# A change to a kernel

A Trainium2 kernel in raw Bass. Each change is traced through the code before it is run; then its result is given, and at the end why.

## The inputs

From the reference program:

~~~python
kernel_name = 'mk_flamingo_gated_d2_seqx_r4_71dd19'
~~~

The reference program's inputs, by name, type and shape:

~~~text
x: float32 [32, 256, 256]
ctx_1024: float32 [32, 256, 256]
g_xattn: float32 [2]
g_ffn: float32 [2]
L0_xattn_wq: float32 [256, 256]
L0_xattn_wk: float32 [256, 256]
L0_xattn_wv: float32 [256, 256]
L0_xattn_wo: float32 [256, 256]
L0_ffn_fast_b: float32 [16, 16]
L0_ffn_w_fc: float32 [1024, 256]
L0_ffn_w_proj: float32 [256, 1024]
L0_ffn_u: float32 [1024, 16]
L0_ffn_v: float32 [16, 256]
L0_ffn_gate: float32 []
L1_ffn_w1: float32 [1024, 256]
L1_ffn_b1: float32 [1024]
L1_ffn_w2: float32 [256, 1024]
L1_ffn_b2: float32 [256]
~~~

## The kernel

This version passes the check below. Parts that the changes do not touch are left out, as marked.

~~~python
from contextlib import ExitStack
import numpy as np
import concourse.bass as bass
from concourse import mybir
F32 = mybir.dt.float32
BF16 = mybir.dt.bfloat16
F16 = mybir.dt.float16
F32R = mybir.dt.float32r
I32 = mybir.dt.int32
ALU = mybir.AluOpType
ACT = mybir.ActivationFunctionType
AX = mybir.AxisListType
P = 128
NB, S, D = 32, 256, 256
NH, DH = 16, 16
F = 1024
RANK = 16
T = S // P
C = D // P
FT = F // P
EPS = 1e-5
BIG = 3.0e38
MAGIC = 12582912.0
RSQRT_SEED = float(0x5F3759DF)
HPG = 4
NG = NH // HPG
HW = P // HPG
NPAIR = 8
Q_PARTS = [0, 1, 0, 1, 2, 0]
K_PARTS = [0, 0, 1, 1, 0, 2]
MAXROW = DH * len(Q_PARTS)
ROWS = 8
NCH = S // ROWS
NBLK = 4
BW = S // NBLK
NSTEP = NCH + NBLK - 1
ND = 4
LEFT = 1024.0
class Batch:
    def __init__(self, half, p):
        self.half, self.p = half, p
        self.n = 2 * half + p
    def off(self, k):
        k += self.p
        return Batch(self.half + k // 2, k % 2)
def done(eng, sem, count, most, tick=None):
    if isinstance(count, int):
        if count <= 0:
            return
        count = min(count, most)
        eng.wait_ge(sem, count)
        return
    eng.wait_ge(sem, count)
    if tick is not None:
        eng.sem_inc(tick, 1)
class Chain:
    def __init__(self, eng, sem):
        self.eng, self.sem, self.base, self.n = eng, sem, 0, 0
    def tick(self, ins):
        self.n += 1
        ins.then_inc(self.sem, 1)
    def link(self, ins):
        self.tick(ins)
        self.hold()
    def hold(self):
        self.eng.wait_ge(self.sem, self.base + self.n)
    def tick_event(self):
        self.n += 1
        self.eng.sem_inc(self.sem, 1)
def newton_rsqrt(v, ch, x, y, a):
    ch.link(v.tensor_scalar(y.bitcast(I32), x.bitcast(I32), -0.5, RSQRT_SEED, ALU.mult, ALU.add))
    for _ in range(3):
        ch.link(v.scalar_tensor_tensor(a, y, -0.5, y, ALU.mult, ALU.mult))
        ch.link(v.tensor_tensor(a, a, x, ALU.mult))
        ch.link(v.scalar_tensor_tensor(y, a, 1.5, y, ALU.add, ALU.mult))
def attention_phase(nc, io, scr):
    with ExitStack() as ctx:
        def sb(name, shape, dt=F32):
            return ctx.enter_context(nc.sbuf_tensor(name, shape, dt))
        def sem(name):
            return ctx.enter_context(nc.semaphore(name))
# ... lines 82 to 121 left out
        s1 = [ctx.enter_context(nc.psum_tensor(f"s1_{r}", [P, T, S], F32)) for r in range(2)]
        s2 = [ctx.enter_context(nc.psum_tensor(f"s2_{r}", [P, T, S], F32)) for r in range(2)]
        oacc = ctx.enter_context(nc.psum_tensor("oacc", [P, 2, S], F32))
        wb = [ctx.enter_context(nc.psum_tensor(f"wb{r}", [P, 2, S], F32)) for r in range(3)]
        (B_TURN_X, B_KEYS, B_TURN_ON, B_PROJ, B_OUT, B_QUERIES, B_VALUES, B_TURN_Y, B_XH2, B_PRODUCTS, B_NORMS,
         B_TURN_O0, B_FC0, B_FC1, B_FC2, B_MAX, B_FC3, B_TURN_O1) = (wb[u % 3] for u in range(18))
        B_FC, B_TURN_O = (B_FC0, B_FC1, B_FC2, B_FC3), (B_TURN_O0, B_TURN_O1)
        names = ["xhat_t", "q_mm", "k_mm", "v_mm", "max_t", "o_t", "on_t", "wo_mm", "xh2_t",
                 "fc_mm", "pr_mm", "y_t", "bb_mm", "ab_mm", "s1_mm", "s2_mm", "av_mm",
                 "xT_cp", "qh_cp", "kh_cp", "vw_cp", "onT_cp", "x2T_cp", "x2_low", "low_mm", "low_cp", "low_low", "relu", "expd", "o_cp", "yT_cp", "bb_cp",
                 "dist", "aa_sum",
                 "ln1", "q_rem", "k_rem", "maxed", "max_split", "normed", "x1_res", "ln2", "x2_res", "ln3",
# ... lines 134 to 140 left out
        NQ = len(K_PARTS) + len(Q_PARTS)
# ... lines 142 to 162 left out
        def there(b):
            return not isinstance(b.n, int) or 0 <= b.n < NB
        @block.sync
        def _(sp):
            def w(s, count, most=NB):
                done(sp, e[s] if isinstance(s, str) else s, count, most, e["sp_tick"])
            def load_x(b):
                w("ln1", b.n - 1)
                sp.dma_start(xin[b.p][:], x_d[b.n].rearrange(tok, p=P)).then_inc(x_in[b.p], 16)
            def load_res(b):
                w("x1_res", b.n - 1)
                sp.dma_start(xres[b.p][:], x_d[b.n].rearrange(tok, p=P)).then_inc(xr_in[b.p], 16)
            def load_ctx(b):
                w("aa_sum", T * (b.n - 1), T * NB)
                sp.dma_start(cin[b.p][:], c_d[b.n].rearrange(tok, p=P)).then_inc(c_in[b.p], 16)
            def load_ctx_turned(b):
                w("v_mm", b.n - 1)
                sp.dma_start(cT[b.p][:], ct_d[b.n].rearrange(feat, p=P)).then_inc(cT_in[b.p], 16)
            def load_ctx_products(b):
                w("ab_mm", b.n - 1)
                sp.dma_start(cD[b.p][:], ct_d[b.n].rearrange(feat, p=P)).then_inc(cD_in[b.p], 16)
            def parts_out(b, parts, made, out, dram):
                w(made, b.n + 1)
                for half in range(2):
                    w(kq_in[1 - b.p][half], 16 * NQ * (b.off(-1).half + 1), 16 * NQ * NB)
                sp.dma_start(dram.rearrange("a (m p) t -> p (a m) t", p=P),
                             parts[:].rearrange("p a m t -> p (a m) t")).then_inc(e[out], 16)
            def stack_in(b, half, out, dram, st, order):
                w("s2_mm", NH * (b.n - 2) + NH // 2 * (half + 1), NH * NB)
                w(out, 16 * (b.n + 1), 16 * NB)
                heads = slice(NH // 2 * half, NH // 2 * (half + 1))
                for blk, part in enumerate(order):
                    sp.dma_start(st[b.p][DH * blk:DH * blk + DH, heads, :],
                                 dram[part].rearrange("(h r) t -> r h t", r=DH)[:, heads, :])\
                        .then_inc(kq_in[b.p][half], 16)
            def max_rows(b):
                w("max_split", b.n + 1)
                w("s2_mm", NH * (b.n - 1), NH * NB)
                for part in range(2):
                    sp.dma_start(qst[b.p][MAXROW + part:MAXROW + part + 1, :, :].rearrange("o h (a t) -> o (h a) t", t=P),
                                 nsp[:, part:part + 1, :].rearrange("m o t -> m o t")).then_inc(e["max_in"], 16)
            def store_x2(b):
                w("x2_res", b.n + 1)
                sp.dma_start(scr["x2"][b.n].rearrange(tok, p=P), x2[:]).then_inc(e["x2_out"], 16)
            def store_d(b):
                w("dist", b.n + 1)
                for t in range(T):
                    sp.dma_start(scr["d"].rearrange("k b (t p) c -> p t b k c", p=P)[:, t, b.n, :, :],
                                 dd[:, t, :].rearrange("p (k c) -> p k c", c=BW)).then_inc(e["d_out"], 16)
            def iteration(i):
                s, a, ct, x, z, y = i.off(1), i.off(2), i.off(3), i.off(4), i.off(-1), i.off(-2)
                if there(s):
                    stack_in(s, 1, "k_out", scr["k"], kst, K_PARTS)
                    stack_in(s, 1, "q_out", scr["q"], qst, Q_PARTS)
                if there(x):
                    load_x(x)
                if there(i):
                    load_res(i)
                    load_ctx(i)
                if there(z):
                    load_ctx_products(z)
                if there(a):
                    parts_out(a, kp, "k_parts", "k_out", scr["k"])
                if there(y):
                    store_x2(y)
                if there(ct):
                    load_ctx_turned(ct)
                if there(a):
                    parts_out(a, qp, "q_parts", "q_out", scr["q"])
                    stack_in(a, 0, "k_out", scr["k"], kst, K_PARTS)
                if there(y):
                    store_d(y)
                if there(a):
                    stack_in(a, 0, "q_out", scr["q"], qst, Q_PARTS)
                if there(s):
                    max_rows(s)
# ... lines 239 to 242 left out
        def _(pe):
            def w(s, count, most=NB):
                done(pe, e[s] if isinstance(s, str) else s, count, most)
            def transposes(dst, src):
                for c in range(C):
                    for t in range(T):
                        last = pe.transpose(dst[:, c, t * P:t * P + P], src[:, t, c * P:c * P + P], ident[:])
                return last
            def project(bank, wt, src, s):
                for m in range(C):
                    for c in range(C):
                        last = pe.matmul(bank[:, m, :], wt[:, c, m * P:m * P + P], src[:, c, :],
                                         start=(c == 0), stop=(c == C - 1))
                last.then_inc(e[s], 1)
            def turn_x(b):
                w("ln1", b.n + 1)
                w("max_split", b.n - 1), w("xT_cp", b.n)
                transposes(B_TURN_X, xhat).then_inc(e["xhat_t"], 1)
            def keys(b):
                w(cT_in[b.p], 16 * (b.half + 1), 16 * NB)
                w("relu", 4 * (b.n - 3), 4 * NB), w("kh_cp", b.n), w("k_rem", b.n)
                project(B_KEYS, wkT, cT[b.p], "k_mm")
            def turn_on(b):
                w("normed", 2 * (b.n + 1), 2 * NB)
                transposes(B_TURN_ON, on).then_inc(e["on_t"], 1)
            def proj(b, t):
                if t == 0:
                    w("sq_low", 4 * (b.n + 1), 4 * NB)
                    w("xT_cp", b.n + 5), w("max_split", b.n + 3)
                for f in range(FT):
                    pe.matmul(B_PROJ[:, t, :], r2l[:, f, t * P:t * P + P], wprT[:, f, :], start=(f == 0), stop=False)
                    last = pe.matmul(B_PROJ[:, t, :], r2h[:, f, t * P:t * P + P], wprT[:, f, :],
                                     start=False, stop=(f == FT - 1))
                if t == T - 1:
                    last.then_inc(e["pr_mm"], 1)
            def out_proj(b):
                w("onT_cp", b.n + 1)
                w("kh_cp", b.n + 4), w("k_rem", b.n + 4), w("relu", 4 * b.n, 4 * NB)
                for t in range(T):
                    for c in range(C):
                        last = pe.matmul(B_OUT[:, t, :], onT[:, c, t * P:t * P + P], woT[:, c, :],
                                         start=(c == 0), stop=(c == C - 1))
                last.then_inc(e["wo_mm"], 1)
            def queries(b):
                w("xT_cp", b.n + 1)
                w("onT_cp", b.n - 2), w("qh_cp", b.n), w("q_rem", b.n)
                project(B_QUERIES, wqT, xT, "q_mm")
            def values_proj(b):
                w("x2_res", b.n - 2)
                w(cT_in[b.p], 16 * (b.half + 1), 16 * NB)
                for t in range(T):
                    for c in range(C):
                        last = pe.matmul(B_VALUES[:, t, :], cT[b.p][:, c, t * P:t * P + P], wvT[:, c, :],
                                         start=(c == 0), stop=(c == C - 1))
                last.then_inc(e["v_mm"], 1)
            def scores1(b, lo, hi):
                for h in range(lo, hi):
                    w("maxed", NH * b.n + h - 1, NH * NB)
                    if h % (NH // 2) == 0:
                        half = h // (NH // 2)
                        w(kq_in[b.p][half], 16 * NQ * (b.half + 1), 16 * NQ * NB)
                    for t in range(T):
                        last = pe.matmul(s1[h % 2][:, t, :], qst[b.p][0:MAXROW, h, t * P:t * P + P],
                                         kst[b.p][0:MAXROW, h, :], start=True, stop=True)
                    last.then_inc(e["s1_mm"], 1)
            def max_transpose(b):
                w("maxed", NH * (b.n + 1), NH * NB)
                w("relu", 4 * (b.n - 2) + 1, 4 * NB), w("vw_cp", b.n + 1)
                pe.transpose(B_MAX[0:2 * NH, 0, 0:P], nmax[:], ident[:]).then_inc(e["max_t"], 1)
            def scores2(b, lo, hi):
                for h in range(lo, hi):
                    w("expd", NH * b.n + h - 1, NH * NB)
                    if h == 0:
                        w("max_in", 32 * (b.n + 1), 32 * NB)
                    for t in range(T):
                        last = pe.matmul(s2[h % 2][:, t, :], kst[b.p][:, h, t * P:t * P + P], qst[b.p][:, h, :],
                                         start=True, stop=True)
                    last.then_inc(e["s2_mm"], 1)
            def values(b, g):
                w("expd", NH * b.n + HPG * (g + 1), NH * NB)
                if g == 0:
                    w("vw_cp", b.n + 1)
                w("o_cp", NG * b.n + g, NG * NB)
                for t in range(T):
                    for j in range(HPG):
                        last = pe.matmul(oacc[HW * j:HW * j + HW, g % 2, :], vw[b.p][:, t, HPG * g + j, :],
                                         pt[(HPG * g + j) % (2 * HPG)][:, t, :],
                                         start=(t == 0), stop=(t == T - 1))
                last.then_inc(e["av_mm"], 1)
            def turn_o(b, half):
                w("o_cp", NG * b.n + 2 * half + 2, NG * NB)
                if half == 0:
                    w("x2T_cp", b.n), w("x2_low", b.n), w("qh_cp", b.n + 3), w("q_rem", b.n + 3)
                else:
                    w("relu", 4 * (b.n - 1) + 3, 4 * NB), w("normed", 2 * b.n + 1, 2 * NB)
                for g in range(2):
                    for t in range(T):
                        last = pe.transpose(B_TURN_O[half][:, t, g * P:g * P + P],
                                            osb[:, 2 * half + g, t * P:t * P + P], ident[:])
                last.then_inc(e["o_t"], 1)
            def turn_y(b):
                w("ln3", b.n + 1)
                w("x1_res", b.n + 2)
                transposes(B_TURN_Y, yn).then_inc(e["y_t"], 1)
            def turn_xh2(b):
                w("ln2", b.n + 1)
                w("qh_cp", b.n + 4), w("q_rem", b.n + 4)
                transposes(B_XH2, xh2).then_inc(e["xh2_t"], 1)
            def products(b):
                w("yT_cp", b.n + 1), w(cD_in[b.p], 16 * (b.half + 1), 16 * NB)
                w("vw_cp", b.n + 4)
                for t in range(T):
                    for c in range(C):
                        last = pe.matmul(B_PRODUCTS[:, t, :], cD[b.p][:, c, t * P:t * P + P], yT[:, c, :],
                                         start=(c == 0), stop=(c == C - 1))
                last.then_inc(e["ab_mm"], 1)
            def row_norms(b):
                w("y_sq", b.n + 1)
                for c in range(C):
                    last = pe.matmul(B_NORMS[:, 0, :], ones[:], ysq[:, c, :], start=(c == 0), stop=(c == C - 1))
                last.then_inc(e["bb_mm"], 1)
            def low_rank(b):
                w("x2T_cp", b.n + 1), w("x2_low", b.n + 1)
                w("x1_res", b.n + 1), w("low_low", b.n)
                for c in range(C):
                    pe.matmul(B_NORMS[:, 1, :], low1[:, c, :], x2h[:, c, :], start=(c == 0), stop=False)
                    last = pe.matmul(B_NORMS[:, 1, :], low1[:, c, :], x2l[:, c, :], start=False, stop=(c == C - 1))
                last.then_inc(e["low_mm"], 1)
            def fc(b, k):
                if k == 0:
                    w("x2T_cp", b.n + 1), w("x2_low", b.n + 1), w("low_low", b.n + 1), w("low_cp", b.n + 1)
                    w("d_part", b.n), w("vw_cp", b.n + 3)
                elif k == 1:
                    w("bb_cp", b.n)
                elif k == 2:
                    w("normed", 2 * (b.n + 1) + 1, 2 * NB)
                else:
                    w("relu", 4 * b.n + 2, 4 * NB)
                for j in range(2):
                    f = 2 * k + j
                    for c in range(C):
                        pe.matmul(B_FC[k][:, j, :], wfcT[:, c, f * P:f * P + P], x2l[:, c, :], start=(c == 0), stop=False)
                        pe.matmul(B_FC[k][:, j, :], wfcT[:, c, f * P:f * P + P], x2h[:, c, :], start=False, stop=False)
                    last = pe.matmul(B_FC[k][:, j, :], low2[:, f * P:f * P + P], lowt[:], start=False, stop=True)
                last.then_inc(e["fc_mm"], 1)
            def iteration(i):
                s, a, z, y = i.off(1), i.off(2), i.off(-1), i.off(-2)
                if there(a):
                    turn_x(a)
                    keys(a)
                if there(z):
                    turn_on(z)
                if there(s):
                    scores1(s, 0, 2)
                if there(y):
                    proj(y, 0)
                if there(s):
                    scores1(s, 2, 4)
                if there(i):
                    scores2(i, 0, 2)
                if there(y):
                    proj(y, 1)
                if there(s):
                    scores1(s, 4, 6)
                if there(i):
                    scores2(i, 2, 4)
                if there(z):
                    out_proj(z)
                if there(a):
                    queries(a)
                if there(i):
                    values(i, 0)
                    scores2(i, 4, 6)
                if there(s):
                    values_proj(s)
                    scores1(s, 6, 8)
                if there(i):
                    scores2(i, 6, 8)
                    values(i, 1)
                if there(y):
                    turn_y(y)
                if there(z):
                    turn_xh2(z)
                if there(y):
                    products(y)
                    row_norms(y)
                if there(z):
                    low_rank(z)
                if there(i):
                    scores2(i, 8, 10)
                if there(s):
                    scores1(s, 8, 10)
                if there(i):
                    turn_o(i, 0)
                if there(z):
                    fc(z, 0)
                if there(i):
                    scores2(i, 10, 12)
                if there(s):
                    scores1(s, 10, 12)
                if there(z):
                    fc(z, 1)
                if there(i):
                    scores2(i, 12, 14)
                if there(s):
                    scores1(s, 12, 14)
                if there(i):
                    values(i, 2)
                    scores2(i, 14, 16)
                if there(s):
                    scores1(s, 14, 16)
                if there(z):
                    fc(z, 2)
                if there(i):
                    values(i, 3)
                if there(s):
                    max_transpose(s)
                if there(z):
                    fc(z, 3)
                if there(i):
                    turn_o(i, 1)
            run(iteration, pe)
        @block.scalar
        def _(act):
            def w(s, count, most=NB):
                done(act, e[s] if isinstance(s, str) else s, count, most)
            def xT_copy(b):
                w("xhat_t", b.n + 1), w("q_mm", b.n)
                act.activation(xT[:], B_TURN_X[:], ACT.Copy).then_inc(e["xT_cp"], 1)
            def kh_copy(b):
                w("k_mm", b.n + 1), w("k_out", 16 * b.n, 16 * NB)
                act.activation(kp[:, 0, :, :], B_KEYS[:], ACT.Copy).then_inc(e["kh_cp"], 1)
            def qh_copy(b):
                w("q_mm", b.n + 1), w("q_out", 16 * b.n, 16 * NB)
                act.activation(qp[:, 0, :, :], B_QUERIES[:], ACT.Copy, scale=1.0 / 16).then_inc(e["qh_cp"], 1)
            def middle_part(b, rem, r, parts, s):
                w(rem, b.n + 1)
                act.activation(parts[:, 1, :, :], r[:], ACT.Copy).then_inc(e[s], 1)
            def onT_copy(b):
                w("on_t", b.n + 1), w("wo_mm", b.n)
                act.activation(onT[:], B_TURN_ON[:], ACT.Copy).then_inc(e["onT_cp"], 1)
            def values_copy(b):
                w("v_mm", b.n + 1), w("av_mm", NG * (b.n - 1), NG * NB)
                for t in range(T):
                    last = act.activation(vw[b.p][:, t, :, 0:DH], B_VALUES[:, t, :].rearrange("p (h m) -> p h m", m=DH),
                                          ACT.Copy)
                last.then_inc(e["vw_cp"], 1)
            def exps(b, lo, hi):
                for h in range(lo, hi):
                    w("s2_mm", NH * b.n + h + 1, NH * NB)
                    w("av_mm", NG * b.n + h // HPG - 1, NG * NB)
                    act.activation(pt[h % (2 * HPG)][:], s2[h % 2][:], ACT.Exp).then_inc(e["expd"], 1)
            def copy_group(b, g):
                w("av_mm", NG * b.n + g + 1, NG * NB)
                w("o_t", 2 * (b.n - 1) + g // 2 + 1, 2 * NB)
                act.activation(osb[:, g, :], oacc[:, g % 2, :], ACT.Copy).then_inc(e["o_cp"], 1)
            def yT_copy(b):
                w("y_t", b.n + 1), w("ab_mm", b.n), w("y_sq", b.n)
                act.activation(yT[:], B_TURN_Y[:], ACT.Copy).then_inc(e["yT_cp"], 1)
            def xh2_copy(b):
                w("xh2_t", b.n + 1), w("fc_mm", 4 * b.n, 4 * NB)
                act.activation(x2h[:], B_XH2[:], ACT.Copy).then_inc(e["x2T_cp"], 1)
            def low_copy(b):
                w("low_mm", b.n + 1), w("fc_mm", 4 * b.n, 4 * NB)
                act.activation(lowt[:], B_NORMS[:, 1, :], ACT.Copy).then_inc(e["low_cp"], 1)
            def bb_copy(b):
                w("bb_mm", b.n + 1), w("low_mm", b.n + 2), w("d_part", b.n)
                act.activation(bbs[:], B_NORMS[:, 0, :], ACT.Copy).then_inc(e["bb_cp"], 1)
            def relu(b, k):
                w("fc_mm", 4 * b.n + k + 1, 4 * NB)
                w("squared", 4 * b.n + k - 1, 4 * NB)
                for j in range(2):
                    last = act.activation(rl[:, k % 2, j, :], B_FC[k][:, j, :], ACT.Relu,
                                          scale=fscl[:, 2 * k + j:2 * k + j + 1])
                last.then_inc(e["relu"], 1)
                w("relu", 4 * b.n + k + 1, 4 * NB)
                if k == 0:
                    w("pr_mm", b.n)
                act.activation(r2h[:, 2 * k:2 * k + 2, :], rl[:, k % 2], ACT.Square).then_inc(e["sq_high"], 1)
            def ctx_squares(b):
                w(c_in[b.p], 16 * (b.half + 1), 16 * NB)
                w("dist", b.n - 1)
                for t in range(T):
                    w("aa_sum", T * b.n + t, T * NB)
                    act.activation(junk[:], cin[b.p][:, t, :], ACT.Square, accum_out=aa[b.p][:, t:t + 1])\
                        .then_inc(e["aa_sum"], 1)
            def distance(b):
                w("d_part", b.n + 1), w("d_out", 16 * T * b.n, 16 * T * NB)
                w("aa_sum", T * (b.n + 1), T * NB)
                for t in range(T):
                    last = act.activation(dd[:, t, :], dt_[:, t, :], ACT.Relu, bias=aa[b.p][:, t:t + 1])
                last.then_inc(e["dist"], 1)
            def iteration(i):
                s, a, z, y = i.off(1), i.off(2), i.off(-1), i.off(-2)
                if there(a):
                    xT_copy(a)
                    kh_copy(a)
                if there(z):
                    onT_copy(z)
                if there(a):
                    middle_part(a, "k_rem", kr, kp, "k_parts_mid")
                if there(z):
                    ctx_squares(z)
                if there(i):
                    exps(i, 0, 4)
                if there(a):
                    qh_copy(a)
                if there(i):
                    copy_group(i, 0)
                    exps(i, 4, 6)
                if there(a):
                    middle_part(a, "q_rem", qr, qp, "q_parts_mid")
                if there(s):
                    values_copy(s)
                if there(i):
                    exps(i, 6, 8)
                    copy_group(i, 1)
                if there(y):
                    yT_copy(y)
                if there(z):
                    xh2_copy(z)
                if there(y):
                    bb_copy(y)
                if there(z):
                    low_copy(z)
                if there(i):
                    exps(i, 8, 10)
                if there(z):
                    relu(z, 0)
                if there(y):
                    distance(y)
                if there(i):
                    exps(i, 10, 12)
                if there(z):
                    relu(z, 1)
                if there(i):
                    exps(i, 12, 14)
                    copy_group(i, 2)
                    exps(i, 14, 16)
                if there(z):
                    relu(z, 2)
                if there(i):
                    copy_group(i, 3)
                if there(z):
                    relu(z, 3)
            run(iteration, act)
        @block.vector
        def _(v):
            sc, nc_ = Chain(v, e["stats_chain"]), Chain(v, e["norm_chain"])
            def w(s, count, most=NB):
                done(v, e[s] if isinstance(s, str) else s, count, most)
            def stats(src, slot):
                for t in range(T):
                    sc.tick(v.bn_stats(ln_st[:, T * slot + t, :], src[:, t, :]))
            def aggregate(lo, hi):
                sc.hold()
                sc.tick_event()
                for col in range(T * lo, T * hi):
                    sc.tick(v.bn_aggr(ln_mv[:, col, :], ln_st[:, col, :]))
                sc.hold()
            def apply_norm(dst, src, s, slot):
                for t in range(T):
                    col = T * slot + t
                    last = v.tensor_scalar(dst[:, t, :], src[:, t, :], ln_mv[:, col, 0:1],
                                           ln_y[:, col:col + 1], ALU.subtract, ALU.mult)
                last.then_inc(e[s], 1)
            def x_stats(b):
                w(x_in[b.p], 16 * (b.half + 1), 16 * NB)
                stats(xin[b.p], 0)
            def ln1(b):
                w("xhat_t", b.n)
                apply_norm(xhat, xin[b.p], "ln1", 0)
            def split_max(b):
                w("max_t", b.n + 1), w("max_in", 32 * b.n, 32 * NB)
                sc.link(v.tensor_copy(nsp[:, 0, :], B_MAX[0:2 * NH, 0, 0:P]))
                v.tensor_tensor(nsp[:, 1, :], B_MAX[0:2 * NH, 0, 0:P], nsp[:, 0, :], ALU.subtract)\
                    .then_inc(e["max_split"], 1)
            def k_remainder(b):
                w("k_mm", b.n + 1), w("kh_cp", b.n + 1), w("k_parts", b.n)
                v.tensor_tensor(kr[:], B_KEYS[:], kp[:, 0, :, :], ALU.subtract).then_inc(e["k_rem"], 1)
            def q_remainder(b):
                w("q_mm", b.n + 1), w("qh_cp", b.n + 1), w("q_parts", b.n)
                v.scalar_tensor_tensor(qr[:], B_QUERIES[:], 1.0 / 16, qp[:, 0, :, :], ALU.mult, ALU.subtract)\
                    .then_inc(e["q_rem"], 1)
            def residual1(b):
                w("wo_mm", b.n + 1), w(xr_in[b.p], 16 * (b.half + 1), 16 * NB)
                w("x2_res", b.n - 1)
                v.scalar_tensor_tensor(x1[b.p][:], B_OUT[:], gates[:, 0:1], xres[b.p][:], ALU.mult, ALU.add)\
                    .then_inc(e["x1_res"], 1)
                w("x1_res", b.n + 1)
                stats(x1[b.p], 1)
            def ln2(b):
                w("xh2_t", b.n)
                apply_norm(xh2, x1[b.p], "ln2", 1)
            def low_squares(b, k):
                w("squared", 4 * b.n + k + 1, 4 * NB), w("sq_high", 4 * b.n + k + 1, 4 * NB)
                if k == 0:
                    w("pr_mm", b.n)
                v.tensor_tensor(r2l[:, 2 * k:2 * k + 2, :], r2[:], r2h[:, 2 * k:2 * k + 2, :], ALU.subtract)\
                    .then_inc(e["sq_low"], 1)
            def low_half(b):
                w("xh2_t", b.n + 1), w("x2T_cp", b.n + 1), w("fc_mm", 4 * b.n, 4 * NB)
                v.tensor_tensor(x2l[:], B_XH2[:], x2h[:], ALU.subtract).then_inc(e["x2_low"], 1)
            def low_rank_half(b):
                w("low_mm", b.n + 1), w("low_cp", b.n + 1)
                for q in (1, 3):
                    rows = slice(32 * q, 32 * q + 32)
                    last = v.tensor_tensor(lowt[rows, :], B_NORMS[rows, 1, :], lowt[rows, :], ALU.subtract)
                last.then_inc(e["low_low"], 1)
            def residual2(b):
                w("pr_mm", b.n + 1), w("x2_out", 16 * b.n, 16 * NB)
                nc_.link(v.tensor_tensor(x2[:], B_PROJ[:], gpr[:], ALU.mult))
                v.tensor_tensor(x2[:], x2[:], x1[b.p][:], ALU.add)\
                    .then_inc(e["x2_res"], 1)
                w("x2_res", b.n + 1)
                stats(x2, 2)
            def ln3(b):
                w("y_t", b.n)
                apply_norm(yn, x2, "ln3", 2)
            def maxima(b, lo, hi):
                for h in range(lo, hi):
                    w("s1_mm", NH * b.n + h + 1, NH * NB)
                    if h == 0:
                        w("max_t", b.n)
                    v.tensor_reduce(nmax[:, T * h:T * h + T], s1[h % 2][:], AX.X, ALU.max, negate=True)\
                        .then_inc(e["maxed"], 1)
            def distance_part(b):
                w("ab_mm", b.n + 1), w("bb_cp", b.n + 1), w("dist", b.n)
                for t in range(T):
                    last = v.scalar_tensor_tensor(dt_[:, t, :], B_PRODUCTS[:, t, :], -2.0, bbs[:], ALU.mult, ALU.add)
                last.then_inc(e["d_part"], 1)
            def normalise(b, half):
                w("o_t", 2 * b.n + half + 1, 2 * NB), w("normed", 2 * b.n + half, 2 * NB)
                o = B_TURN_O[half][:].rearrange("p t (h m) -> p t h m", m=HW)
                nc_.link(v.reciprocal(rs[:], o[:, :, :, DH]))
                w("on_t", b.n)
                v.tensor_tensor(on[:, :, half * P:half * P + P].rearrange("p t (h m) -> p t h m", m=DH),
                                o[:, :, :, 0:DH], rs[:].unsqueeze(3).broadcast_to((P, T, NH // 2, DH)), ALU.mult)\
                    .then_inc(e["normed"], 1)
            def iteration(i):
                s, a, nx, z, y = i.off(1), i.off(2), i.off(3), i.off(-1), i.off(-2)
                if there(a):
                    k_remainder(a)
                if there(nx):
                    x_stats(nx)
                if there(s):
                    maxima(s, 0, 4)
                if there(y):
                    residual2(y)
                if there(s):
                    maxima(s, 4, 6)
                if there(z):
                    residual1(z)
                slots = [k for k, b in enumerate((nx, z, y)) if there(b)]
                if slots:
                    aggregate(slots[0], slots[-1] + 1)
                    c = slice(T * slots[0], T * (slots[-1] + 1))
                    vv, yy, aa_ = ln_v[:, c], ln_y[:, c], ln_a[:, c]
                    nc_.link(v.tensor_scalar(vv, ln_mv[:, c, 1], EPS, None, ALU.add))
                    newton_rsqrt(v, nc_, vv, yy, aa_)
                if there(y):
                    ln3(y)
                if there(z):
                    ln2(z)
                if there(a):
                    q_remainder(a)
                if there(nx):
                    ln1(nx)
                if there(s):
                    maxima(s, 6, 8)
                if there(z):
                    low_half(z)
                    low_rank_half(z)
                if there(y):
                    distance_part(y)
                if there(s):
                    maxima(s, 8, 10)
                if there(i):
                    normalise(i, 0)
                if there(s):
                    maxima(s, 10, 12)
                if there(z):
                    low_squares(z, 0)
                if there(s):
                    maxima(s, 12, 14)
                if there(z):
                    low_squares(z, 1)
                if there(s):
                    maxima(s, 14, 16)
                    split_max(s)
                if there(z):
                    low_squares(z, 2)
                if there(i):
                    normalise(i, 1)
                if there(z):
                    low_squares(z, 3)
            run(iteration, v, (sc, nc_))
        @block.gpsimd
        def _(pool):
            def w(s, count, most=NB):
                done(pool, e[s], count, most, e["pool_tick"])
            def parts(b, made, r, pt_):
                w(made + "_mid", b.n + 1)
                pool.tensor_tensor(pt_[:, 2, :, :], r[:], pt_[:, 1, :, :], ALU.subtract).then_inc(e[made], 1)
            def squares(b):
                for k in range(4):
                    w("relu", 4 * b.n + k + 1, 4 * NB)
                    w("sq_low", 4 * b.n + k, 4 * NB)
                    pool.tensor_tensor(r2[:], rl[:, k % 2], rl[:, k % 2], ALU.mult)\
                        .then_inc(e["squared"], 1)
            def y_squares(b):
                w("yT_cp", b.n + 1), w("bb_mm", b.n)
                pool.tensor_tensor(ysq[:], yT[:], yT[:], ALU.mult).then_inc(e["y_sq"], 1)
            def iteration(i):
                a, z, y = i.off(2), i.off(-1), i.off(-2)
                if there(a):
                    parts(a, "k_parts", kr, kp)
                    parts(a, "q_parts", qr, qp)
                if there(y):
                    y_squares(y)
                if there(z):
                    squares(z)
            run(iteration, pool)
def setup_weights(nc, io, o):
    with ExitStack() as ctx:
        def sb(name, shape, dt=F32):
            return ctx.enter_context(nc.sbuf_tensor(name, shape, dt))
        def sem(name):
            return ctx.enter_context(nc.semaphore(name))
# ... lines 772 to 779 left out
        ps = [ctx.enter_context(nc.psum_tensor(f"su{r}", [P, 4 * P], F32)) for r in range(6)]
# ... lines 781 to 814 left out
        def _(act):
            act.wait_ge(small, 96)
            act.activation(o["gates"][:], gin[:, 0:4], ACT.Tanh).then_inc(tanhd, 1)
            act.wait_ge(tanhd, 1)
# ... lines 819 to 910 left out
def alignment_phase(nc, io, scr, vin, vout):
    with ExitStack() as ctx:
        def sb(name, shape, dt=F32):
            return ctx.enter_context(nc.sbuf_tensor(name, shape, dt))
        def sem(name):
            return ctx.enter_context(nc.semaphore(name))
# ... lines 917 to 929 left out
        gate = [ctx.enter_context(nc.psum_tensor(f"gate{p}", [P, ROWS, BW], F32)) for p in range(2)]
        diff = [ctx.enter_context(nc.psum_tensor(f"diff{p}", [P, ROWS, BW], F32)) for p in range(2)]
        ps = [ctx.enter_context(nc.psum_tensor(f"pp{r}", [P, 512], F32)) for r in range(4)]
# ... lines 933 to 939 left out
        def live(s):
            return [k for k in range(NBLK) if 0 <= s - k < NCH]
        def quad(k):
            return slice(NB * k, NB * k + NB)
        def loaded(s):
            return 16 * sum(len(live(x)) for x in range(s % ND, s + 1, ND))
        def stored(s):
            return 16 * sum(len(live(x)) for x in range(s % 2, s + 1, 2))
        @block.sync
        def _(sp):
            def load(s):
                if s >= ND:
                    sp.wait_ge(chained, s - ND + 1)
                for k in live(s):
                    lo = (s - k) * ROWS
                    sp.dma_start(dist[s % ND][quad(k), :, :], scr["d"][k, :, lo:lo + ROWS, :]).then_inc(d_in[s % ND], 16)
            def store(s):
                sp.wait_ge(stepped, s + 1)
                for k in live(s):
                    lo = (s - k) * ROWS
                    sp.dma_start(steps[:, lo:lo + ROWS, k * BW:k * BW + BW], step[s % 2][quad(k), :, :])\
                        .then_inc(g_in[s % 2], 16)
# ... lines 962 to 993 left out
            def root(s):
                act.wait_ge(d_in[s % ND], loaded(s))
                act.activation(dist[s % ND][:], dist[s % ND][:], ACT.Sqrt).then_inc(rooted, 1)
            def exchange(s):
                act.wait_ge(chained, s + 1)
                for k in range(NBLK - 1):
                    last = act.activation(cost[1 - s % 2][quad(k + 1), :, 0:1], cost[s % 2][quad(k), :, BW:BW + 1], ACT.Copy)
                last.then_inc(exchanged, 1)
            def carry_on(s):
                act.wait_ge(lasted, s + 1)
                for k in range(NBLK - 1):
                    last = act.activation(carry[1 - s % 2][quad(k + 1), :], far[s % 2][quad(k), :, BW - 1], ACT.Copy)
                last.then_inc(carried, 1)
            def evacuate(s):
                act.wait_ge(diffed, s + 1)
                if s >= 2:
                    act.wait_ge(g_in[s % 2], stored(s - 2))
                act.activation(step[s % 2][:], diff[s % 2][:], ACT.Copy, bias=1.0, scale=0.5).then_inc(stepped, 1)
# ... lines 1012 to 1025 left out
            def gates_of(s):
                q = s % 2
                pe.wait_ge(flags, s + 1)
                if s >= 2:
                    pe.wait_ge(lasted, s - 1)
                pe.matmul(gate[q][:], one16[:], diag[q][:], start=True, stop=False)
                pe.matmul(gate[q][:], left16[:], left[q][:], start=False, stop=True).then_inc(gated, 1)
            def differences(s):
                q = s % 2
                pe.wait_ge(lasted, s + 1)
                if s >= 1:
                    pe.wait_ge(carried, s)
                if s >= 2:
                    pe.wait_ge(stepped, s - 1)
                pe.matmul(diff[q][:], neg16[:], far[q][:], start=True, stop=False)
                pe.matmul(diff[q][:, :, 1:BW], one16[:], far[q][:, :, 0:BW - 1], start=False, stop=False)
                pe.matmul(diff[q][:, :, 0], one16[:], carry[q][:], start=False, stop=True).then_inc(diffed, 1)
# ... lines 1043 to 1060 left out
            def top(s):
                q = s % 2
                v.wait_ge(gated, s + 1)
                if s >= 1:
                    v.wait_ge(carried, s)
                v.scalar_tensor_tensor(gate[q][:, :, 0], carry[q][:], 2.0, gate[q][:, :, 0], ALU.add, ALU.min)\
                    .then_inc(topped, 1)
            def last_up(s):
                q = s % 2
                v.wait_ge(topped, s + 1)
                if s >= 2:
                    v.wait_ge(diffed, s - 1)
                v.tensor_tensor_scan(far[q][:].rearrange("p r c -> p (r c)"), adds[:].rearrange("p r c -> p (r c)"),
                                     gate[q][:].rearrange("p r c -> p (r c)"), 0.0, ALU.add, ALU.min).then_inc(lasted, 1)
# ... lines 1075 to 1121 left out
def last_layer_phase(nc, io, scr, vin, vout, out):
    with ExitStack() as ctx:
        def sb(name, shape, dt=F32):
            return ctx.enter_context(nc.sbuf_tensor(name, shape, dt))
        def sem(name):
            return ctx.enter_context(nc.semaphore(name))
# ... lines 1128 to 1155 left out
        pe_x = ctx.enter_context(nc.psum_tensor("pe_x", [P, T, D], F32))
        pt_x = ctx.enter_context(nc.psum_tensor("pt_x", [P, C + 1, S], BF16))
        ph = [ctx.enter_context(nc.psum_tensor(f"ph{t}", [P, F], F32)) for t in range(T)]
        pt_h = ctx.enter_context(nc.psum_tensor("pt_h", [P, FT, P], BF16))
        po = ctx.enter_context(nc.psum_tensor("po", [P, T, D], F32))
# ... lines 1161 to 1170 left out
        FIRST, LAST = -6, NB + 2
        def there(n):
            return 0 <= n < NB
        @block.sync
        def _(sp):
            def w(s, count):
                if count > 0:
                    sp.wait_ge(e[s], count)
            def load(n):
                w("expand", n - 2)
                sp.dma_start(cx[n % 3][:], io["ctx_1024"][n].rearrange(tok, p=P)).then_inc(cx_in[n % 3], 16)
                w("x3_res", n - 2)
                sp.dma_start(x2[n % 3][:], scr["x2"][n].rearrange(tok, p=P)).then_inc(x2_in[n % 3], 16)
            def store(n):
                w("x4_res", n + 1)
                sp.dma_start(out[n].rearrange(tok, p=P), xo[n % 2][:]).then_inc(o_out[n % 2], 16)
# ... lines 1187 to 1195 left out
            def w(s, count):
                if count > 0:
                    pe.wait_ge(e[s], count)
            def expand(n):
                w("masked", n + 1), w("x3_res", n)
                pe.wait_ge(cx_in[n % 3], 16 * (n // 3 + 1))
                for j in range(T):
                    for t in range(T):
                        last = pe.matmul(pe_x[:, j, :], mask[n % 2][:, t, j * P:j * P + P], cx[n % 3][:, t, :],
                                         start=(t == 0), stop=(t == T - 1))
                last.then_inc(e["expand"], 1)
            def turn_x(n):
                w("x_round", n + 1), w("inv_parts", n + 1), w("xqT_cp", n)
                for c in range(C + 1):
                    for t in range(T):
                        last = pe.transpose(pt_x[:, c, t * P:t * P + P], xq[:, t, c * P:c * P + P], identb[:])
                last.then_inc(e["xq_t"], 1)
            def hidden(n):
                w("xqT_cp", n + 1)
                for t in range(T):
                    w("gelu", 2 * (n - 1) + t + 1)
                    for j in range(2):
                        for c in range(C + 1):
                            last = pe.matmul(ph[t][:, 512 * j:512 * j + 512], xqT[:, c, t * P:t * P + P],
                                             w1T[:, c, 512 * j:512 * j + 512], start=(c == 0), stop=(c == C))
                    last.then_inc(e["h_mm"], 1)
            def turn_h(n, t):
                w("h_round", 2 * n + t + 1), w("hqT_cp", 2 * n + t)
                for f in range(FT):
                    last = pe.transpose(pt_h[:, f, :], hq[n % 2][t][:, f * P:f * P + P], identb[:])
                last.then_inc(e["hq_t"], 1)
            def output(n):
                w("x4_res", n)
                for t in range(T):
                    w("hqT_cp", 2 * n + t + 1)
                    for f in range(FT):
                        last = pe.matmul(po[:, t, :], hqT[t][:, f, :], w2T[:, f, :], start=(f == 0), stop=(f == FT - 1))
                last.then_inc(e["o_mm"], 1)
# ... lines 1234 to 1248 left out
            def w(s, count):
                if count > 0:
                    act.wait_ge(e[s], count)
            def gelu(n, t):
                w("h_mm", 2 * n + t + 1), w("h_scaled", 2 * (n - 2) + t + 1)
                act.activation(gl[n % 2][t][:], ph[t][:], ACT.Gelu, scale=backx[n % 4][:, t:t + 1])\
                    .then_inc(e["gelu"], 1)
            def squares(n, t):
                w("gelu", 2 * n + t + 1), w("squares", 2 * (n - 1) + t + 1)
                w("h_scaled", 2 * (n - 1))
                act.activation(sq[t][:], gl[n % 2][t][:], ACT.Square, accum_out=ssum[n % 2][:, t:t + 1])\
                    .then_inc(e["squares"], 1)
            def distance(n):
                w("masked", n - 1)
                for t in range(T):
                    last = act.activation(apart[n % 2][:, t, :], iota[:], ACT.Square, bias=mid[:, t, n:n + 1])
                last.then_inc(e["distance"], 1)
            def round_x(n):
                w("x_scaled", n + 1), w("xq_t", n)
                act.activation(xq[:, :, 0:D], xr[:], ACT.Copy, bias=-MAGIC).then_inc(e["x_round"], 1)
            def xqT_copy(n):
                w("xq_t", n + 1), w("h_mm", 2 * n)
                act.activation(xqT[:], pt_x[:], ACT.Copy).then_inc(e["xqT_cp"], 1)
            def hqT_copy(n, t):
                w("hq_t", 2 * n + t + 1), w("o_mm", n)
                act.activation(hqT[t][:], pt_h[:], ACT.Copy).then_inc(e["hqT_cp"], 1)
# ... lines 1275 to 1297 left out
            def w(s, count):
                if count > 0:
                    pool.wait_ge(e[s], count)
            def bias(n):
                w("x3_res", n + 1), w("x4_res", n - 5)
                for t in range(T):
                    last = pool.tensor_tensor(x3b[n % 6][:, t, :], x3[:, t, :], b2[:], ALU.add)
                last.then_inc(e["x3_bias"], 1)
            def inverse_parts(n):
                w("x_factors", n + 1), w("xq_t", n)
                hi, mid_, lo = xq[:, :, D:D + 3], xq[:, :, D + 3:D + 5], xq[:, :, D + 5]
                pc.link(pool.tensor_scalar(inv[:], q0[n % 2][:, 0:T], wback[:, 0:1], None, ALU.mult))
                pc.link(pool.tensor_copy(hi, inv[:].unsqueeze(2).broadcast_to((P, T, 3))))
                pc.link(pool.tensor_tensor(rest[:, 0, :], inv[:], xq[:, :, D], ALU.subtract))
                pc.link(pool.tensor_copy(mid_, rest[:, 0, :].unsqueeze(2).broadcast_to((P, T, 2))))
                pc.link(pool.tensor_tensor(rest[:, 1, :], rest[:, 0, :], xq[:, :, D + 3], ALU.subtract))
                pool.tensor_copy(lo, rest[:, 1, :]).then_inc(e["inv_parts"], 1)
            def round_h(n, t):
                w("h_scaled", 2 * n + t + 1), w("hq_t", 2 * (n - 2) + t + 1)
                pool.tensor_scalar(hq[n % 2][t][:], hr_[t][:], -MAGIC, 1.0, ALU.add, ALU.mult)\
                    .then_inc(e["h_round"], 1)
# ... lines 1319 to 1331 left out
            def w(s, count):
                if count > 0:
                    v.wait_ge(e[s], count)
            def path_mask(n, t):
                w("distance", n + 1)
                if t == 0:
                    w("expand", n - 1)
                ins = v.tensor_scalar(mask[n % 2][:, t, :], apart[n % 2][:, t, :], reach[:, t, n:n + 1], None, ALU.is_le)
                if t == T - 1:
                    ins.then_inc(e["masked"], 1)
            def residual(n):
                w("expand", n + 1), w("x3_bias", n)
                v.wait_ge(x2_in[n % 3], 16 * (n // 3 + 1))
                v.scalar_tensor_tensor(x3[:], pe_x[:], gates[:, 1:2], x2[n % 3][:], ALU.mult, ALU.add)\
                    .then_inc(e["x3_res"], 1)
            def stats(n, t):
                w("x3_res", n + 1)
                ce.tick(v.bn_stats(st[:, t, :], x3[:, t, :]))
            def aggregate(n):
                ce.hold()
                for t in range(T):
                    ce.tick(v.bn_aggr(mv[:, t, :], st[:, t, :]))
            def centre(n, t):
                ce.tick(v.tensor_scalar(xc[n % 2][:, t, :], x3[:, t, :], mv[:, t, 0:1], None, ALU.subtract))
            def x_variance(n):
                ce.tick(v.tensor_scalar(var[n % 2][:, 0:T], mv[:, :, 1], 1.0 + EPS, EPS * EPS, ALU.mult, ALU.add))
            def x_maxima(n):
                ce.hold()
                ce.tick(v.tensor_reduce(amax[n % 2][:, 0:T], xc[n % 2][:], AX.X, ALU.max, apply_absolute_value=True))
            def h_maxima(n):
                for t in range(T):
                    w("gelu", 2 * n + t + 1)
                    fa.tick(v.tensor_reduce(amax[n % 2][:, T + t:T + t + 1], gl[n % 2][t][:], AX.X, ALU.max,
                                            apply_absolute_value=True))
                w("squares", 2 * (n + 1))
                fa.tick(v.tensor_scalar(var[n % 2][:, T:2 * T], ssum[n % 2][:], 1.0 / F, EPS, ALU.mult, ALU.add))
            def output(n, t):
                w("x3_bias", n + 1), w("o_mm", n + 1)
                if n >= 2:
                    v.wait_ge(o_out[n % 2], 16 * (n // 2))
                ins = v.scalar_tensor_tensor(xo[n % 2][:, t, :], po[:, t, :], backh[n % 4][:, t:t + 1],
                                             x3b[n % 6][:, t, :], ALU.mult, ALU.add)
                if t == T - 1:
                    ins.then_inc(e["x4_res"], 1)
            def scale_x(n):
                w("x_round", n)
                for t in range(T):
                    last = v.tensor_scalar(xr[:, t, :], xc[n % 2][:, t, :], q[n % 2][:, t:t + 1], MAGIC, ALU.mult, ALU.add)
                last.then_inc(e["x_scaled"], 1)
            def scale_h(n):
                for t in range(T):
                    w("h_round", 2 * (n - 1) + t + 1)
                    v.tensor_scalar(hr_[t][:], gl[n % 2][t][:], q[n % 2][:, T + t:T + t + 1], MAGIC, ALU.mult, ALU.add)\
                        .then_inc(e["h_scaled"], 1)
# ... lines 1386 to 1484 left out
def setup_last_weights(nc, io, o):
    with ExitStack() as ctx:
        def sb(name, shape, dt=F32):
            return ctx.enter_context(nc.sbuf_tensor(name, shape, dt))
        def sem(name):
            return ctx.enter_context(nc.semaphore(name))
# ... lines 1491 to 1496 left out
        ps = [ctx.enter_context(nc.psum_tensor(f"sl{r}", [P, P], BF16)) for r in range(2)]
        tot = ctx.enter_context(nc.psum_tensor("tot", [P, 512], F32))
# ... lines 1499 to 1535 left out
        def _(act):
            act.wait_ge(loaded, 80)
            act.activation(o["gates"][:], gin[:], ACT.Tanh).then_inc(tanhd, 1)
            act.wait_ge(tanhd, 1)
# ... lines 1540 to 1566 left out
        def _(pe):
            pe.wait_ge(consts, 1)
            pe.wait_ge(summed, 1)
            pe.matmul(tot[:, 0:2], ones[:], part[:], start=True, stop=True).then_inc(totals, 1)
            pe.wait_ge(quant, 1)
            for k, (src, _) in enumerate(jobs):
                if k >= 2:
                    pe.wait_ge(copied, k - 1)
                pe.transpose(ps[k % 2][:], src, o["identb"][:]).then_inc(turned, 1)
def build(nc, io, out):
    scr = {
        "q": nc.dram_tensor("q_parts_dram", (3, D, S), BF16).ap(),
        "k": nc.dram_tensor("k_parts_dram", (3, D, S), BF16).ap(),
        "x2": nc.dram_tensor("x2_dram", (NB, S, D), F32).ap(),
        "d": nc.dram_tensor("dist_dram", (NBLK, NB, S, BW), F32).ap(),
    }
    attention_phase(nc, io, scr)
    with nc.sbuf_tensor("vin", [P, T, NB], F32) as vin, nc.sbuf_tensor("vout", [P, T, NB], F32) as vout:
        alignment_phase(nc, io, scr, vin, vout)
        last_layer_phase(nc, io, scr, vin, vout, out)
_TURNED = ['L0_xattn_wq', 'L0_xattn_wk', 'L0_xattn_wv', 'L0_xattn_wo', 'L0_ffn_fast_b']
_INS = ['x', 'ctx_1024', 'g_xattn', 'g_ffn', 'L0_xattn_wq', 'L0_xattn_wk', 'L0_xattn_wv', 'L0_xattn_wo',
        'L0_ffn_fast_b', 'L0_ffn_w_fc', 'L0_ffn_w_proj', 'L0_ffn_u', 'L0_ffn_v', 'L0_ffn_gate',
        'L1_ffn_w1', 'L1_ffn_b1', 'L1_ffn_w2', 'L1_ffn_b2']
def kernel(**inputs):
# ... lines 1592 to 1597 left out
    for name in _INS:
# ... lines 1599 to 1604 left out
        io[name] = nc.dram_tensor(f"in_{name}_dram", a.shape, _mybir.dt.from_np(a.dtype), kind="ExternalInput").ap()
    turned = _np.ascontiguousarray(_np.swapaxes(inputs['ctx_1024'], 1, 2))
    arrays["in_ctx_T_dram"] = turned
    io["ctx_T"] = nc.dram_tensor("in_ctx_T_dram", turned.shape, _mybir.dt.from_np(turned.dtype),
                                 kind="ExternalInput").ap()
    out = nc.dram_tensor("out_0_dram", (NB, S, D), F32, kind="ExternalOutput").ap()
# ... lines 1611 to 1614 left out
~~~

## The check

Each version is built for the chip and then run in the instruction-level simulator with its race detector on. The run must end, and the outputs must be finite and agree with the reference within bounds. A version can fail by a data race, a semaphore race, a deadlock, NaN or inf, wrong values, a read of memory that it has not written, or a refusal by the build. The simulator fills memory that was never written with NaN and refuses most reads of bytes that still belong to an earlier tile.

## Change 1, to the kernel above

~~~diff
--- before.py
+++ after.py
@@ -370,7 +370,7 @@
                 last.then_inc(e["low_mm"], 1)
             def fc(b, k):
                 if k == 0:
-                    w("x2T_cp", b.n + 1), w("x2_low", b.n + 1), w("low_low", b.n + 1), w("low_cp", b.n + 1)
+                    w("x2T_cp", b.n + 1), w("x2_low", b.n + 1)
                     w("d_part", b.n), w("vw_cp", b.n + 3)
                 elif k == 1:
                     w("bb_cp", b.n)
@@ -383,6 +383,8 @@
                     for c in range(C):
                         pe.matmul(B_FC[k][:, j, :], wfcT[:, c, f * P:f * P + P], x2l[:, c, :], start=(c == 0), stop=False)
                         pe.matmul(B_FC[k][:, j, :], wfcT[:, c, f * P:f * P + P], x2h[:, c, :], start=False, stop=False)
+                    if f == 0:
+                        w("low_low", b.n + 1), w("low_cp", b.n + 1)
                     last = pe.matmul(B_FC[k][:, j, :], low2[:, f * P:f * P + P], lowt[:], start=False, stop=True)
                 last.then_inc(e["fc_mm"], 1)
             def iteration(i):
@@ -561,10 +563,10 @@
                     yT_copy(y)
                 if there(z):
                     xh2_copy(z)
+                if there(z):
+                    low_copy(z)
                 if there(y):
                     bb_copy(y)
-                if there(z):
-                    low_copy(z)
                 if there(i):
                     exps(i, 8, 10)
                 if there(z):
~~~

### Trace

1. Hunks in order.
 - PE `fc(b, 0)`: the waits on `low_low` and `low_cp` at `b.n + 1` leave the head of the tile. Touches bank `B_FC0`, `x2h`, `x2l`.
 - PE `fc`, inner loop: for `f == 0` those two waits now stand after four matmuls and before the one that reads `lowt`.
 - ACT `iteration`: `low_copy(z)` moves ahead of `bb_copy(y)`. Touches `lowt`, `bbs`, `B_NORMS` and semaphores `low_cp`, `bb_cp`.

2. Bank map. Each `wb` tile is `[P, 2, S]` F32: 2 × 256 × 4 = 2048 bytes a partition, one whole PSUM bank. Names take `wb[u % 3]`: `B_PRODUCTS` (9), `B_FC0` (12), `B_MAX` (15) and `B_VALUES` (6) are `wb[0]`; `B_NORMS` (10), `B_FC1` (13) and `B_FC3` (16) are `wb[1]`; `B_TURN_O0` (11) and `B_FC2` (14) are `wb[2]`. So `B_NORMS[:, 0, :]` and `B_NORMS[:, 1, :]` are two halves of one bank.

3. Hunks 1 and 2: is `lowt` still complete before PE reads it? With k = 0, j = 0, f = 0, PE issues c = 0 and c = 1, then waits, then issues the matmul on `lowt[:]`. For f = 1 and k = 1..3 the wait is already behind on the same queue. `w("low_low", b.n + 1), w("low_cp", b.n + 1)` closes the read.

4. Do the earlier four matmuls enter `wb[0]` too soon? They need `x2h` and `x2l`, covered by `x2T_cp` and `x2_low`. The bank's previous users are `B_VALUES`, released by `w("vw_cp", b.n + 3)`, and `B_PRODUCTS`, released by `w("d_part", b.n)`. For z = 1, y = 0 that is `d_part >= 1`, after both `distance_part` reads. At z = 0 there is no y, and the count 0 skips the wait correctly. An accumulation group held open over a wait keeps its bits, since no other matmul enters that bank in between. Nothing breaks here.

5. Hunk 3: deadlock? `low_copy(z)` needs `low_mm >= z.n + 1` and `fc_mm >= 4 * z.n`, both from PE work ahead of `fc(z, 0)`. `bb_copy(y)` needs `bb_mm`, `low_mm >= y.n + 2`, which is the same value because z.n = y.n + 1, and the previous `d_part`. DVE's `distance_part(y)` needs `bb_cp`, which does not wait on DVE work of this trip. No cycle.

6. Hunk 3: who else reads `wb[1]` at that time? On DVE, `low_rank_half(b)` waits `w("low_mm", b.n + 1), w("low_cp", b.n + 1)` and reads `B_NORMS[rows, 1, :]` for rows 32–63 and 96–127. On ACT, `bb_copy` reads `B_NORMS[:, 0, :]` over all 128 partitions, quadrants 1 and 3 included.

7. Is that pair ordered? Before the change `bb_copy(y)` preceded `low_copy(z)` on ACT's FIFO, and the increment of `low_cp` followed both reads, so DVE began after them. Now take i = 2 (y = 0, z = 1): `low_copy(1)` raises `low_cp` to 2; DVE may start `low_rank_half(1)`; ACT goes on to `bb_copy(0)`, whose waits `bb_mm >= 1` and `low_mm >= 2` have passed and whose `d_part` count 0 is skipped. Neither names `low_low`. DVE's first wait on `bb_cp` is in `distance_part(y)`, after `low_rank_half(z)`. So the two are unordered.

8. Does read against read matter? The Trainium skill's PSUM page states that two different engines on one bank × 32-partition quadrant raise a collision, a ScalarE read with a VectorE read included, even at disjoint columns, and readers mostly get wrong data. The existing `w("low_mm", b.n + 2)` in `bb_copy` guards precisely such disjoint halves against PE.

9. Middle and last trips: at y = 10, z = 11, `bb_copy(10)` needs `d_part >= 10`, from the trip before, so the overlap recurs. At y = 30, z = 31 likewise; at y = 31 no z exists. PE's `fc(z, 1)` writes `wb[1]` only after `bb_cp >= z.n` and the f = 0 waits, so PE stays clear. The body of `run` is left out and is not relied on.

10. Weighing: the PE edit holds and there is no hang. The swapped ACT order leaves `bb_copy(y)` and `low_rank_half(z)` in the same bank and quadrants with no order, first at i = 2. The expected failure is a PSUM bank conflict, ahead of any wrong values it might cause. The remaining doubt is whether the detector counts two reads.

Verdict before the run: it fails with a data race (chance of passing: 17 in 100).

### Result

The version failed with a data race.

~~~text
PsumBankConflict: PSUM bank conflict (core 0): DVE READ(wb1) and the earlier Activation READ(wb1) both use PSUM bank 6, partitions 32-63, and nothing orders them: the earlier instruction is Activation instruction #108 and engine DVE is only synchronized with Activation instructions through #107.
Prior Instruction I-4650 : ACT Activation wait:S[low_mm]>=2 out=[dt.float32@bbs_set:[[256, 128], [1, 256]]] in=[dt.float32@wb1_set:[[512, 128], [1, 256]], 0, 1, 0] func=ActivationFunctionType.Copy  update:S[bb_cp]++1
Current Instruction I-6271 : DVE TensorTensor wait:S[low_cp]>=2 out=[dt.float32r@lowt_set+8192:[[256, 32], [1, 256]]] in=[dt.float32@wb1_set+16640:[[512, 32], [1, 256]], dt.float32r@lowt_set+8192:[[256, 32], [1, 256]]] op=AluOpType.subtract 
~~~

## Trying a fix

Step 7 found this fault. `I-4650`, which writes `bbs`, is `bb_copy(0)`; `I-6271`, waiting `low_cp>=2`, is `low_rank_half(1)` on rows 32–63. Activation #108 is `bb_copy(0)`, and DVE's wait covers only through #107. DVE needs `bb_cp >= b.n` there.

~~~diff
--- before.py
+++ after.py
@@ -647,5 +647,5 @@
                 v.tensor_tensor(x2l[:], B_XH2[:], x2h[:], ALU.subtract).then_inc(e["x2_low"], 1)
             def low_rank_half(b):
-                w("low_mm", b.n + 1), w("low_cp", b.n + 1)
+                w("low_mm", b.n + 1), w("low_cp", b.n + 1), w("bb_cp", b.n)
                 for q in (1, 3):
                     rows = slice(32 * q, 32 * q + 32)
~~~

For z = y + 1, `bb_cp >= z.n` means `bb_copy(y)` has finished, so both row slices read after it. At z = 0 the wait is skipped. The new risk is a deadlock, but `bb_copy(y)` needs only `d_part >= y.n`, from the previous trip, and PE work ahead of `fc(z, 0)`. The next `bb_cp` increment follows `distance_part(y)`, so the count is safe. The left-out `run` leaves little doubt. Chance of passing: 93 in 100.

The patched version passed the check.

The run confirms that `w("bb_cp", b.n)` orders the pair and brings no deadlock; the patched version was not run on a chip. The patch cures the fault. It gives up the overlap of `low_rank_half(z)` with `bb_copy(y)`, so `low_low` again follows `bb_copy(y)`, as before the change. A `low_low` wait at `b.n + 2` in `bb_copy` is another place, not tried. The moved PE waits were not tested alone.

## Why change 1 failed

The rule that decides the case comes from the Trainium skill's PSUM page: two engines may not use one bank and quadrant unordered, even for two reads of disjoint columns. Before the change, `bb_copy(y)` stood ahead of `low_copy(z)` on ACT's in-order queue, so a wait for `low_cp` covered both reads.

On a chip (not run) overlap would raise `PSUM_COLLISION` and mostly give the readers wrong data, by the same page.

The trace in hindsight. The forecast before the first run was right. Step 7 decided it and step 8 supplied the rule; the result settles step 10's doubt, since the detector does count two reads.

Step 5 is false where it says of `bb_cp` that it "does not wait on DVE work of this trip": `bb_copy(y)` waits for `low_mm` at z.n + 1, which PE's `low_rank(z)` raises only after `x2_low` from this trip's `low_half(z)`, and for `bb_mm`, which follows `turn_y(y)` and so this trip's `ln3(y)`. Both stand ahead of `low_rank_half(z)` and `distance_part(y)` on DVE, so the conclusion that there is no cycle holds, also with the wait that the patch adds.

Step 9's later trips repeat the same order, but the message shows only the first. No second fault appeared, and the patched version keeps the moved PE waits.

To carry over. When two PSUM accesses on one engine swap places, reads included, check which semaphore increment used to follow both, and whether another engine released by it now touches the same bank and quadrant with nothing ordering it against the access that moved behind the increment.
